# A change to a kernel

A Trainium2 kernel in Tile. Each change is traced through the code before it is run; then its result is given, and at the end why.

## The inputs

From the reference program:

~~~python
kernel_name = 'mk_cond_seq_d2_seqx_r4_2b03b8'
~~~

The reference program's inputs, by name, type and shape:

~~~text
x: float32 [32, 64, 512]
pos_BxS: int32 [32, 64]
cond_2048: float32 [32, 512]
L0_cond_ln1_w: float32 [512]
L0_cond_ln1_tw: float32 [512, 512]
L0_cond_ln2_w: float32 [512]
L0_cond_ln2_tw: float32 [512, 512]
L0_cond_Wq: float32 [512, 512]
L0_cond_Wk: float32 [64, 512]
L0_cond_Wv: float32 [64, 512]
L0_cond_Wo: float32 [512, 512]
L0_cond_Wg: float32 [2048, 512]
L0_cond_Wu: float32 [2048, 512]
L0_cond_Wd: float32 [512, 2048]
L1_cond_W_ada: float32 [1024, 512]
L1_cond_b_ada: float32 [1024]
L1_cond_Wq: float32 [512, 512]
L1_cond_Wkd: float32 [128, 512]
L1_cond_Wku: float32 [128, 128]
L1_cond_Wvu: float32 [128, 128]
L1_cond_Wo: float32 [512, 512]
~~~

## The kernel

This version passes the check below.

~~~python
from contextlib import ExitStack
import numpy as np
import concourse.bass as bass
import concourse.tile as tile
from concourse import mybir
from concourse._compat import with_exitstack
from concourse.masks import make_identity
F32 = mybir.dt.float32
I32 = mybir.dt.int32
AF = mybir.ActivationFunctionType
ALU = mybir.AluOpType
AX = mybir.AxisListType
PSUM = bass.MemoryType.PSUM
P = 128
B, S, D = 32, 64, 512
T = B * S
KC = D // P
UT = 256
US = UT // S
NU = T // UT
GT = 512
NG = T // GT
FF = 2048
NF = FF // P
HD0, HALF0 = 64, 32
HD1, HALF1 = 32, 16
NKV1 = 4
LAT = 128
EPS0, EPS1 = 1e-6, 1e-5
INV_FREQ0 = (
    1.0, 0.7498942, 0.56234133, 0.4216965, 0.31622776, 0.23713736,
    0.17782794, 0.13335215, 0.1, 0.074989416, 0.05623413, 0.04216965,
    0.03162278, 0.023713736, 0.017782794, 0.013335215, 0.01, 0.0074989423,
    0.0056234132, 0.004216965, 0.0031622779, 0.0023713738, 0.0017782794, 0.0013335214,
    0.001, 0.0007498942, 0.0005623413, 0.0004216965, 0.0003162278, 0.00023713738,
    0.00017782794, 0.00013335215,
)
TURN = (0.15911865234375, 3.628432750701904e-05, 6.4192136051133275e-09, 1.4247115856860781e-12)
ROUND = 12582912.0
TWO_PI = float(np.nextafter(np.float32(2 * np.pi), np.float32(0)))
C_COND, C_VECS, C_CS1, C_MASK, C_FREQ = 0, KC * B, KC * B + 16, KC * B + 16 + 2 * S, KC * B + 20 + 2 * S
C_ALL = C_FREQ + 1
class Job:
    def __init__(self, pieces, total=1.0, rank=0):
        self.pieces, self.total, self.rank = pieces, total, rank
        self.done, self.ready = 0.0, 0.0
class Order:
    def __init__(self):
        self.now = 0.0
    def run(self, jobs, until=None, width=99):
        waiting = [j for j in jobs if j.rank > 0]
        live = [j for j in jobs if j.rank <= 0]
        while True:
            while waiting and sum(j.rank > 0 for j in live) < width:
                live.append(waiting.pop(0))
            if not live or (until is not None and until not in live):
                return live + waiting
            able = [j for j in live if j.ready <= self.now] or [min(live, key=lambda j: j.ready)]
            job = min(able, key=lambda j: (max(j.rank, 0), j.done / j.total))
            self.now = max(self.now, job.ready)
            got = next(job.pieces, None)
            if got is None:
                live.remove(job)
                continue
            cost, latency = got
            self.now += cost
            job.done += cost
            job.ready = self.now + latency
@with_exitstack
def two_blocks(ctx: ExitStack, tc: tile.TileContext, a: dict, out: bass.AP):
    nc = tc.nc
    const = ctx.enter_context(tc.tile_pool(name="const", bufs=1))
    wk = ctx.enter_context(tc.tile_pool(name="wk", bufs=2))
    psum = ctx.enter_context(tc.tile_pool(name="psum", bufs=2, space=PSUM))
    BANKS = {"at": 2, "gu": 2, "acc": 4}
    def bank(tag, name):
        return psum.tile([P, 512], F32, tag=tag, name=name, bufs=BANKS[tag])
    homes = {"now": ("at",), "n": 0}
    def abank(name):
        tags = homes["now"]
        homes["n"] += 1
        return bank(tags[homes["n"] % len(tags)], name)
    def fixed(tag, shape, dtype=F32):
        return const.tile(shape, dtype, tag=tag, name=tag)
    def work(tag, shape, name, bufs=2):
        return wk.tile(shape, F32, tag=tag, name=name, bufs=bufs)
    ident = fixed("ident", [P, P])
    make_identity(nc, ident)
    ones = fixed("ones", [P, P])
    nc.gpsimd.memset(ones, 1.0 / D)
    spread = fixed("spread", [P, US, P])
    nc.gpsimd.memset(spread, 0.0)
    for q in range(US):
        rows = slice(q * HALF0, (q + 1) * HALF0)
        block = ident[rows, rows].unsqueeze(1).to_broadcast([HALF0, 4, HALF0])
        nc.gpsimd.tensor_copy(spread[rows, q].rearrange("p (q f) -> p q f", f=HALF0), block)
    sign_of = fixed("sign_of", [P, 1])
    nc.vector.memset(sign_of[:64], 1.0)
    nc.vector.memset(sign_of[64:], -1.0)
    eps0 = fixed("eps0", [P, 1])
    nc.gpsimd.memset(eps0, EPS0)
    eps1 = fixed("eps1", [P, 1])
    nc.gpsimd.memset(eps1, EPS1)
    small = fixed("small", [P, C_ALL])
    nc.sync.dma_start(small, a["small"])
    condT = small[:, C_COND:C_VECS].rearrange("p (k b) -> p k b", b=B)
    vecs = small[:, C_VECS:C_CS1]
    cs1 = small[:, C_CS1:C_MASK].rearrange("p (w s) -> p w s", s=S)
    kmask = small[:, C_MASK:C_FREQ]
    freq = small[:, C_FREQ:C_ALL]
    kblk0 = [fixed(f"kblk0{i}", [P, US, 2, S]) for i in range(2)]
    vblk0 = [fixed(f"vblk0{i}", [P, US, 2, S]) for i in range(2)]
    vblk1 = [fixed(f"vblk1{i}", [P, US, 2, 2 * HD1]) for i in range(2)]
    s0a = fixed("s0a", [P, KC, B])
    s0b = fixed("s0b", [P, KC, B])
    s1 = fixed("s1", [P, KC, B])
    t1 = fixed("t1", [P, KC, B])
    angle = fixed("angle", [P, 2, NU * S])
    wqkv = fixed("wqkv", [P, KC, 640])
    wo0 = fixed("wo0", [P, KC, D])
    wq1 = fixed("wq1", [P, KC, D])
    wkd = fixed("wkd", [P, KC, LAT])
    wkv1 = fixed("wkv1", [P, 2, P])
    wo1 = fixed("wo1", [P, KC, D])
    x_units = {}
    XB = NU - 1
    def load_x(u):
        xt = work("x", [P, KC, UT], f"x_{u}", XB)
        nc.sync.dma_start(xt, a["x"][u])
        x_units[u] = xt
    MW = 4
    chunks = {}
    def load_chunks(upto):
        for j in range(len(chunks), min(upto, NG * NF)):
            t = work("mw", [P, 3, 512], f"mw_{j}", MW)
            nc.sync.dma_start(t, a["wmlp"][j % NF])
            chunks[j] = t
    mods = []
    def load_mod(i):
        if i < 2:
            t = work("h2", [P, KC, D], f"mod_{i}", 2)
            nc.sync.dma_start(t, a["mod"][i])
            mods.append([t[:, :, c * P : (c + 1) * P] for c in range(KC)])
            return
        mods.append([])
        for j in range(2):
            t = work("mw", [P, KC, D // 2], f"mod_{i}_{j}", MW)
            nc.sync.dma_start(t, a["mod"][i][:, :, j * 256 : (j + 1) * 256])
            mods[i] += [t[:, :, c * P : (c + 1) * P] for c in range(2)]
    load_mod(0)
    load_x(0)
    posi = work("pT", [P, GT], "posi", 3).bitcast(I32)
    nc.sync.dma_start(posi, a["pos"])
    nc.sync.dma_start(wqkv, a["wqkv"])
    load_x(1)
    load_mod(1)
    nc.sync.dma_start(wo0, a["wo0"])
    load_mod(2)
    load_mod(3)
    load_x(2)
    load_x(3)
    def modulation(i):
        dst = (s0a, s0b, s1, t1)[i]
        ps = abank(f"ps_mod{i}")
        for k in range(KC):
            for c in range(KC):
                nc.tensor.matmul(
                    ps[c * B : (c + 1) * B, :P],
                    condT[:, k, :],
                    mods[i][c][:, k, :],
                    start=(k == 0),
                    stop=(k == KC - 1),
                )
        rows = work("latT", [P, UT], f"rows_{i}", 1)[:, :P]
        nc.vector.tensor_copy(rows, ps[:, :P])
        yield 1.2, 0.5
        pt = abank(f"pt_mod{i}")
        nc.tensor.transpose(pt[:, :P], rows, ident)
        got = pt[:, :P].rearrange("p (c b) -> p c b", b=B)
        v = vecs[:, KC * i : KC * (i + 1)].unsqueeze(2).to_broadcast([P, KC, B])
        if i < 2:
            nc.vector.scalar_tensor_tensor(dst, got, 1.0, v, ALU.add, ALU.mult)
        elif i == 2:
            nc.vector.scalar_tensor_tensor(dst, got, 1.0, v, ALU.add, ALU.add)
        else:
            nc.vector.tensor_tensor(dst, got, v, ALU.add)
        yield 0.1, 0.0
    def angles(u0, u1):
        cols = slice(u0 * S, u1 * S)
        def room(tag, name, bufs):
            return work(tag, [P, 512], f"{name}_{u0}", bufs)[:, : (u1 - u0) * S]
        posf, sign = room("u", "posf", 2), room("v", "sign", 2)
        ang, lo, hi, prod = (room("p", n, 4) for n in ("ang", "lo", "hi", "prod"))
        acc, rnd = angle[:, 0, cols], angle[:, 1, cols]
        nc.vector.tensor_copy(posf, posi[:, cols])
        nc.vector.tensor_scalar(sign, posf, 0.0, None, ALU.is_ge)
        nc.vector.tensor_scalar(sign, sign, 2.0, -1.0, ALU.mult, ALU.add)
        nc.vector.tensor_tensor(posf, posf, sign, ALU.mult)
        nc.vector.tensor_scalar(ang, posf, freq, None, ALU.mult)
        nc.vector.scalar_tensor_tensor(lo, ang, 4097.0, ang, ALU.mult, ALU.subtract)
        nc.vector.scalar_tensor_tensor(hi, ang, 4097.0, lo, ALU.mult, ALU.subtract)
        nc.vector.tensor_tensor(lo, ang, hi, ALU.subtract)
        def fraction(dst, src):
            nc.vector.tensor_scalar(rnd, src, ROUND, ROUND, ALU.add, ALU.subtract)
            nc.vector.tensor_tensor(dst, src, rnd, ALU.subtract)
        first = True
        for piece, turn in ((hi, 0), (hi, 1), (lo, 0), (hi, 2), (lo, 1)):
            nc.vector.tensor_scalar(prod, piece, TURN[turn], None, ALU.mult)
            if first:
                fraction(acc, prod)
                first = False
            else:
                fraction(prod, prod)
                nc.vector.tensor_tensor(acc, acc, prod, ALU.add)
        nc.vector.scalar_tensor_tensor(acc, lo, TURN[2], acc, ALU.mult, ALU.add)
        nc.vector.scalar_tensor_tensor(acc, ang, TURN[3], acc, ALU.mult, ALU.add)
        fraction(prod, acc)
        nc.vector.tensor_scalar(lo, prod, 0.25, None, ALU.add)
        fraction(hi, lo)
        nc.scalar.activation(acc, hi, AF.Sin, scale=TWO_PI)
        nc.scalar.activation(rnd, prod, AF.Sin, scale=TWO_PI)
        nc.vector.tensor_tensor(rnd, rnd, sign, ALU.mult)
    def tables(u, r):
        ps = abank(f"tab_{u}").rearrange("p (i b s) -> p i b s", i=2, s=S)
        for b in range(US):
            nc.tensor.matmul(
                ps[:, :, b], spread[:, b], angle[:, :, u * S : (u + 1) * S], start=True, stop=True
            )
        cs = work("cs", [P, 2, UT], f"cs_{u}", 2)
        cos, sin = cs[:, 0], cs[:, 1]
        ps = ps.rearrange("p i b s -> p i (b s)")
        nc.vector.tensor_tensor(cos, ps[:, 0], r, ALU.mult)
        nc.vector.scalar_tensor_tensor(sin, ps[:, 1], sign_of, r, ALU.mult, ALU.mult)
        return cos, sin
    def per_seq(s, u):
        return s[:, :, US * u : US * (u + 1)].unsqueeze(3).to_broadcast([P, KC, US, S])
    def by_seq(ap):
        return ap.rearrange("p c (b s) -> p c b s", s=S)
    def all_chunks(row):
        return row.unsqueeze(1).to_broadcast([P, KC, UT])
    RING = {"h": 4, "p": 4, "pT": 3, "sq": 1, "latT": 1, "kr": 1}
    def space(room, tag, columns, name):
        if room is not None and tag in room:
            return room[tag].pop(0)[:, :columns]
        return work(tag, [P, columns], f"{name}", RING.get(tag, 2))
    def mean_of(t, lean, name):
        if lean:
            ps = abank(name)
            for k in range(KC):
                nc.tensor.matmul(ps[:, :UT], ones, t[:, k], start=(k == 0), stop=(k == KC - 1))
        else:
            nc.gpsimd.tensor_tensor(t[:, 0:2], t[:, 0:2], t[:, 2:4], ALU.add)
            nc.gpsimd.tensor_tensor(t[:, 0], t[:, 0], t[:, 1], ALU.add)
            yield 0.0, 3.5
            ps = abank(name)
            nc.tensor.matmul(ps[:, :UT], ones, t[:, 0], start=True, stop=True)
        return ps[:, :UT]
    def inverse_root(mean, eps, r):
        nc.scalar.activation(r, mean, AF.Sqrt, bias=eps)
        nc.vector.reciprocal(r, r)
    def rms(u, s, h, lean, name):
        x = x_units[u]
        sq = work("h" if lean else "sq", [P, KC, UT], f"sq_{name}", 4 if lean else 1)
        nc.scalar.activation(sq, x, AF.Square)
        if lean:
            c = KC // 2
            for e, part in ((nc.vector, slice(0, c)), (nc.gpsimd, slice(c, KC))):
                to = h[:, part].rearrange("p c (b s) -> p c b s", s=S)
                of = x[:, part].rearrange("p c (b s) -> p c b s", s=S)
                by = s[:, part, US * u : US * (u + 1)].unsqueeze(3).to_broadcast([P, c, US, S])
                e.tensor_tensor(to, of, by, ALU.mult)
            yield 0.0, 1.5
        else:
            nc.gpsimd.tensor_tensor(by_seq(h), by_seq(x), per_seq(s, u), ALU.mult)
        ps = yield from mean_of(sq, lean, f"ms_{name}")
        r = work("r", [P, UT], f"r_{name}", 2)
        inverse_root(ps, eps0, r)
        return r
    def project(ps, w, cols, h):
        for k in range(KC):
            nc.tensor.matmul(ps, w[:, k, cols], h[:, k, :], start=(k == 0), stop=(k == KC - 1))
    def rotate(dst, src, cos, sin, shape, name, room=None):
        rows = dst.shape[0]
        half = rows // 2
        lo, hi = slice(0, half), slice(half, rows)
        u, v = (space(room, tag, 512, f"{tag}_{name}") for tag in "uv")
        def cut(t, r):
            t = t[r, : shape[1] * shape[2]]
            return t.rearrange("p (c t) -> p c t", t=shape[2])
        every = slice(0, rows)
        nc.vector.tensor_tensor(cut(u, every), src[every], cos, ALU.mult)
        nc.vector.tensor_tensor(cut(v, lo), src[hi], sin[hi], ALU.mult)
        nc.vector.tensor_tensor(cut(v, hi), src[lo], sin[lo], ALU.mult)
        nc.gpsimd.tensor_tensor(dst, cut(u, every), cut(v, every), ALU.add)
    def softmax(sc, scale, name, p):
        heads = [P, 8, S]
        s3 = sc.rearrange("p (h k) -> p h k", k=S)
        mx = work("mx", [P, 8], f"mx_{name}", 3)
        nc.vector.tensor_reduce(mx, s3, AX.X, ALU.max)
        p3 = p.rearrange("p (h k) -> p h k", k=S)
        nc.vector.tensor_tensor(p3, s3, mx.unsqueeze(2).to_broadcast(heads), ALU.subtract)
        nc.scalar.activation(p, p, AF.Exp, scale=scale)
        sm = work("sm", [P, 8], f"sm_{name}", 3)
        nc.vector.tensor_reduce(sm, p3, AX.X, ALU.add)
        nc.vector.reciprocal(sm, sm)
        nc.gpsimd.tensor_tensor(p3, p3, sm.unsqueeze(2).to_broadcast(heads), ALU.mult)
        return p
    def turned(p, name, pT):
        pp = abank(f"pp_{name}").rearrange("p (c t) -> p c t", c=KC)
        for c in range(KC):
            nc.tensor.transpose(pp[:, c, :], p[:, c * P : (c + 1) * P], ident)
        nc.scalar.copy(pT, pp.rearrange("p c t -> p (c t)"))
        return pT
    def output(u, cT, w, name):
        x = x_units[u]
        for h in range(2):
            po = abank(f"po_{name}_{h}").rearrange("p (c t) -> p c t", c=2)
            for c in range(2):
                o = 2 * h + c
                project(po[:, c], w, slice(o * P, (o + 1) * P), cT)
            nc.vector.tensor_tensor(x[:, 2 * h : 2 * h + 2], x[:, 2 * h : 2 * h + 2], po, ALU.add)
            yield 3.4, 0.0
    h2s = {}
    def attention0(u, lean=False, early=None):
        g = u // 2
        half = slice((u % 2) * UT, (u % 2 + 1) * UT)
        kb, vb = kblk0[u % 2], vblk0[u % 2]
        h = work("h", [P, KC, UT], f"h0_{u}", 4)
        norm = rms(u, s0a, h, lean, f"a{u}")
        yield next(norm)
        if early:
            early()
        r = yield from norm
        cos, sin = tables(u, r)
        yield 1.0, 0.0
        qT = work("qT", [P, KC, UT], f"qT0_{u}", 2)
        def query(i):
            q = abank(f"q0_{u}_{i}").rearrange("p (c t) -> p c t", c=2)
            for c in range(2):
                project(q[:, c], wqkv, slice((2 * i + c) * P, (2 * i + c + 1) * P), h)
            two = [P, 2, UT]
            rotate(
                qT[:, 2 * i : 2 * i + 2],
                q,
                cos.unsqueeze(1).to_broadcast(two),
                sin.unsqueeze(1).to_broadcast(two),
                two,
                f"q0_{u}_{i}",
            )
        query(0)
        yield 3.4, 0.0
        kv = abank(f"kv0_{u}")
        project(kv[:, :UT], wqkv, slice(D, D + P), h)
        ku = work("u", [P, 512], f"ku_{u}")[:HD0, :UT]
        kw = work("v", [P, 512], f"kw_{u}")[:HD0, :UT]
        a_, b_ = slice(0, HALF0), slice(HALF0, HD0)
        nc.vector.tensor_tensor(ku, kv[:HD0, :UT], cos[:HD0], ALU.mult)
        nc.vector.tensor_tensor(kw[a_], kv[b_, :UT], sin[HD0 : HD0 + HALF0], ALU.mult)
        nc.vector.tensor_tensor(kw[b_], kv[a_, :UT], sin[a_], ALU.mult)
        vT = work("vT", [P, US, 2, S], f"vT_{u}", 1)
        twice = [HD0, US, 2, S]
        nc.vector.tensor_tensor(
            vT[HD0:],
            kv[HD0:, :UT].rearrange("p (b s) -> p b s", s=S).unsqueeze(2).to_broadcast(twice),
            r[HD0:].rearrange("p (b s) -> p b s", s=S).unsqueeze(2).to_broadcast(twice),
            ALU.mult,
        )
        for i, part in enumerate((a_, b_)):
            for hh in range(2):
                to = slice((2 * i + hh) * HALF0, (2 * i + hh + 1) * HALF0)
                ins = [t[part].rearrange("p (b s) -> p b s", s=S) for t in (ku, kw)]
                nc.vector.tensor_tensor(kb[to, :, hh, :], *ins, ALU.add)
        yield 1.7, 0.0
        query(1)
        yield 3.4, 0.0
        vt = abank(f"vt_{u}").rearrange("p (b d) -> p b d", d=P)
        for b in range(US):
            nc.tensor.transpose(vt[:, b, :HD0], vT[HD0:, b].rearrange("p r s -> p (r s)"), ident[HD0:, HD0:])
        for i in range(2):
            rows = slice(i * S, (i + 1) * S)
            nc.scalar.copy(vb[rows, :, i, :], vt[rows, :, :HD0])
        yield 0.3, 4.5
        ps = []
        for t in range(2):
            sc = abank(f"sc0_{u}_{t}")
            for c in range(KC):
                for b in range(2):
                    rows = slice(b * S, (b + 1) * S)
                    cols = slice((2 * t + b) * S, (2 * t + b + 1) * S)
                    nc.tensor.matmul(
                        sc[rows, c * P : (c + 1) * P],
                        qT[:, c, cols],
                        kb[:, 2 * t + b].rearrange("p h k -> p (h k)"),
                        start=True,
                        stop=True,
                    )
            ps.append(softmax(sc, HD0**-0.5, f"0_{u}_{t}", space(None, "p", 512, f"p0_{u}_{t}")))
            yield 1.0, 5.0 * t
        cT = work("h", [P, KC, UT], f"cT0_{u}", 4)
        for t in range(2):
            pT = turned(ps[t], f"0_{u}_{t}", space(None, "pT", 512, f"pT0_{u}_{t}")).rearrange("p (c t) -> p c t", c=KC)
            yield 0.5, 1.2
            cx = abank(f"cx0_{u}_{t}").rearrange("p (b c s) -> p b c s", b=2, c=KC)
            for b in range(2):
                nc.tensor.matmul(
                    cx[:, b],
                    vb[:, 2 * t + b].rearrange("p r d -> p (r d)"),
                    pT[:, :, b * S : (b + 1) * S],
                    start=True,
                    stop=True,
                )
            to = cT[:, :, t * P : (t + 1) * P].rearrange("p c (b s) -> p b c s", s=S)
            for b in range(2):
                nc.scalar.copy(to[:, b], cx[:, b])
            yield 0.9, 1.5 * t
        yield from output(u, cT, wo0, f"0_{u}")
        if u % 2 == 0:
            h2s[g] = work("h2", [P, KC, GT], f"h2_{g}", 2)
        h = h2s[g][:, :, half]
        r = yield from rms(u, s0b, h, lean, f"b{u}")
        nc.vector.tensor_tensor(h, h, all_chunks(r), ALU.mult)
        yield 0.43, 0.0
    def attention1(u, room=None):
        vb = room["vb"] if room else vblk1[u % 2]
        x = x_units[u]
        lean = room is not None
        def tile4(tag, name):
            return space(room, tag, KC * UT, name).rearrange("p (c t) -> p c t", t=UT)
        h = tile4("h", f"h1_{u}")
        if lean:
            mean = yield from mean_of(x, True, f"mean_{u}")
        else:
            sums = tile4("sq", f"sum_{u}")
            nc.gpsimd.tensor_tensor(sums[:, 0:2], x[:, 0:2], x[:, 2:4], ALU.add)
            nc.gpsimd.tensor_tensor(sums[:, 0], sums[:, 0], sums[:, 1], ALU.add)
            yield 0.0, 3.5
            mean = abank(f"mean_{u}")[:, :UT]
            nc.tensor.matmul(mean, ones, sums[:, 0], start=True, stop=True)
        nc.vector.tensor_tensor(h, x, all_chunks(mean), ALU.subtract)
        sq = tile4("sq", f"sq1_{u}")
        nc.scalar.activation(sq, h, AF.Square)
        nc.gpsimd.tensor_tensor(by_seq(h), by_seq(h), per_seq(s1, u), ALU.mult)
        yield 0.43, 3.0
        var = yield from mean_of(sq, lean, f"var_{u}")
        r = space(room, "r", UT, f"r_c{u}")
        inverse_root(var, eps1, r)
        nc.vector.tensor_tensor(h, h, all_chunks(r), ALU.mult)
        nc.gpsimd.tensor_tensor(by_seq(h), by_seq(h), per_seq(t1, u), ALU.add)
        yield 0.43, 5.5
        lat = abank(f"lat_{u}")
        project(lat[:, :UT], wkd, slice(0, LAT), h)
        latT = space(room, "latT", UT, f"latT_{u}")
        nc.scalar.copy(latT, lat[:, :UT])
        yield 1.7, 0.0
        qT = tile4("qT", f"qT1_{u}")
        cos, sin = cs1[:, 0, :], cs1[:, 1, :]
        def query(i):
            q = abank(f"q1_{u}_{i}")
            for c in range(2):
                project(q[:, c * UT : (c + 1) * UT], wq1, slice((2 * i + c) * P, (2 * i + c + 1) * P), h)
            many = [P, 2 * US, S]
            rotate(
                qT[:, 2 * i : 2 * i + 2].rearrange("p c (b s) -> p (c b) s", s=S),
                q.rearrange("p (c s) -> p c s", s=S),
                cos.unsqueeze(1).to_broadcast(many),
                sin.unsqueeze(1).to_broadcast(many),
                many,
                f"q1_{u}_{i}",
                room,
            )
        query(0)
        yield 3.4, 0.0
        kv = abank(f"kv1_{u}")
        nc.tensor.matmul(kv[:, :UT], wkv1[:, 0], latT, start=True, stop=True)
        for t in range(2):
            nc.tensor.matmul(
                kv[:, UT + t * P : UT + (t + 1) * P], latT[:, t * P : (t + 1) * P], wkv1[:, 1], start=True, stop=True
            )
        kr = space(room, "kr", UT, f"kr_{u}").rearrange("p (b s) -> p b s", s=S)
        few = [P, US, S]
        rotate(
            kr,
            kv[:, :UT].rearrange("p (b s) -> p b s", s=S),
            cos.unsqueeze(1).to_broadcast(few),
            sin.unsqueeze(1).to_broadcast(few),
            few,
            f"k1_{u}",
            room,
        )
        kb = space(room, "kb1", KC * UT, f"kb1_{u}").rearrange("p (b g s) -> p b g s", b=US, g=NKV1)
        wide = [P, US, NKV1, S]
        mask = kmask.unsqueeze(1).unsqueeze(3).to_broadcast(wide)
        nc.gpsimd.tensor_tensor(kb, kr.unsqueeze(2).to_broadcast(wide), mask, ALU.mult)
        for t in range(2):
            for b in range(2):
                v = kv[b * S : (b + 1) * S, UT + t * P : UT + (t + 1) * P]
                v = v.rearrange("p (m r d) -> p m r d", m=2, r=2)
                for r in range(2):
                    nc.scalar.copy(
                        vb[r * S : (r + 1) * S, 2 * t + b, :, r * HD1 : (r + 1) * HD1], v[:, :, r, :]
                    )
        yield 0.9, 0.0
        query(1)
        yield 3.4, 4.5
        cT = tile4("h", f"cT1_{u}")
        for t in range(2):
            ps = []
            for h_ in range(2):
                sc = abank(f"sc1_{u}_{t}_{h_}")
                for j in range(2):
                    for b in range(2):
                        cols = slice((2 * t + b) * S, (2 * t + b + 1) * S)
                        nc.tensor.matmul(
                            sc[b * S : (b + 1) * S, j * 256 : (j + 1) * 256],
                            qT[:, 2 * h_ + j, cols],
                            kb[:, 2 * t + b].rearrange("p g k -> p (g k)"),
                            start=True,
                            stop=True,
                        )
                ps.append(softmax(sc, HD1**-0.5, f"1_{u}_{t}_{h_}", space(room, "p", 512, f"p1_{u}_{t}_{h_}")))
                yield 1.0, 5.0 * h_
            pTs = []
            for h_ in range(2):
                pT = turned(ps[h_], f"1_{u}_{t}_{h_}", space(room, "pT", 512, f"pT1_{u}_{t}_{h_}"))
                pTs.append(pT.rearrange("p (j m t) -> p j m t", j=2, m=2))
                yield 0.5, 1.2 * h_
            cx = abank(f"cx1_{u}_{t}").rearrange("p (b c s) -> p b c s", b=2, c=KC)
            for h_ in range(2):
                for b in range(2):
                    for m in range(2):
                        nc.tensor.matmul(
                            cx[m * S : (m + 1) * S, b, 2 * h_ : 2 * h_ + 2, :],
                            vb[:, 2 * t + b, m, :],
                            pTs[h_][:, :, m, b * S : (b + 1) * S],
                            start=True,
                            stop=True,
                        )
            to = cT[:, :, t * P : (t + 1) * P].rearrange("p c (b s) -> p b c s", s=S)
            for b in range(2):
                nc.scalar.copy(to[:, b], cx[:, b])
            yield 1.0, 1.5 * t
        yield from output(u, cT, wo1, f"1_{u}")
        nc.sync.dma_start(out[u], x)
    def mlp(g):
        h = h2s[g]
        accs = [bank("acc", f"down_{g}_{c}") for c in range(KC)]
        def down(f, act):
            w = chunks[g * NF + f][:, 2]
            for c in range(KC):
                nc.tensor.matmul(accs[c], w[:, c * P : (c + 1) * P], act, start=(f == 0), stop=(f == NF - 1))
            load_chunks(g * NF + f + 1 + MW)
        before = None
        for f in range(NF):
            w = chunks[g * NF + f]
            gate, up = bank("gu", f"gate_{g}_{f}"), bank("gu", f"up_{g}_{f}")
            for ps, i in ((gate, 0), (up, 1)):
                for k in range(KC):
                    nc.tensor.matmul(
                        ps, w[:, i, k * P : (k + 1) * P], h[:, k, :], start=(k == 0), stop=(k == KC - 1)
                    )
                if i == 0:
                    sg = work("sg", [P, GT], f"sg_{g}_{f}", 2)
                    nc.scalar.activation(sg, gate, AF.Silu)
                yield 3.4, 0.0
            act = work("act", [P, GT], f"act_{g}_{f}", 3)
            nc.vector.tensor_tensor(act, sg, up, ALU.mult)
            if before is not None:
                down(*before)
                yield 3.4, 0.0
            before = f, act
        down(*before)
        for i in range(2):
            x = x_units[2 * g + i]
            for c in range(KC):
                nc.vector.tensor_tensor(x[:, c], x[:, c], accs[c][:, i * UT : (i + 1) * UT], ALU.add)
        yield 3.4, 0.0
    A0, A1, M = 21.0, 24.0, 164.0
    order = Order()
    def first(u, rank=0):
        return Job(attention0(u), A0, rank)
    def second(u, rank=0):
        return Job(attention1(u), A1, rank)
    def other_mods():
        for i in range(1, 4):
            yield from modulation(i)
    def after(*jobs):
        for j in jobs:
            yield from j
    def early():
        angles(0, 2)
        for z in (kblk0[0], vblk0[0], kblk0[1], vblk0[1], *vblk1):
            nc.gpsimd.memset(z, 0.0)
    homes["now"] = ("at", "gu", "acc", "acc")
    for _ in modulation(0):
        pass
    head = [
        Job(attention0(0, True, early), A0, 1),
        Job(attention0(1, True), A0, 2),
        Job(other_mods(), 5.4, 3),
    ]
    order.run(head)
    load_chunks(MW)
    for w, key in ((wq1, "wq1"), (wkd, "wkd"), (wkv1, "wkv1"), (wo1, "wo1")):
        nc.sync.dma_start(w, a[key])
    for u in range(4, XB):
        load_x(u)
    homes["now"] = ("at",)
    angles(2, NU)
    held = {0: (), 1: (0,), 2: (1, 2), 3: (3, 4)}
    for g in range(NG):
        if g == 2:
            load_x(7)
        jobs = [Job(mlp(g), M)]
        if g + 1 < NG:
            jobs.append(Job(after(attention0(2 * g + 2), attention0(2 * g + 3)), 2 * A0))
        if held[g]:
            jobs.append(Job(after(*(attention1(u) for u in held[g])), len(held[g]) * A1))
        order.run(jobs)
    homes["now"] = ("at", "gu", "acc", "acc")
    def own(i, vb):
        big = [work("mw", [P, 1536], f"own_mw{i}_{j}", MW) for j in range(2)]
        eight = work("h2", [P, 2048], f"own_h2{i}", 2)
        p = [eight[:, j * 512 : (j + 1) * 512] for j in range(4)]
        sq = big[1][:, :1024]
        return {
            "vb": vb,
            "h": [big[0][:, :1024], sq],
            "sq": [sq],
            "latT": [big[0][:, 1024:1280]],
            "kr": [big[0][:, 1280:]],
            "u": [big[1][:, 1024:]] * 3,
            "v": [work("act", [P, 512], f"own_v{i}", 3)] * 3,
            "p": p[:2] * 2,
            "pT": p[2:] * 2,
        }
    nc.gpsimd.memset(vblk0[0], 0.0)
    rooms = [{"vb": vblk1[1]}, own(0, vblk1[0]), own(1, vblk0[0])]
    for tag, ring, cols in (("qT", "h", 1024), ("kb1", "h", 1024), ("r", "sg", UT)):
        rooms[2][tag] = [work(ring, [P, cols], f"own_{tag}", RING.get(ring, 2))]
    tail = [Job(attention1(5 + i, room), A1, 1 + i) for i, room in enumerate(rooms)]
    order.run(tail, width=3)
def _lay(w):
    return np.ascontiguousarray(w.T.reshape(-1, P, w.shape[0]).transpose(1, 0, 2))
def _column(v):
    return v.reshape(-1, P).T
def kernel(**inputs):
    import concourse.bacc as bacc
    from concourse.bass_utils import run_bass_kernel_spmd as run
    i = {k: np.asarray(v) for k, v in inputs.items()}
    wq0 = i["L0_cond_Wq"].reshape(4, 2, 2, HALF0, D).transpose(0, 2, 1, 3, 4).reshape(D, D)
    wq1 = i["L1_cond_Wq"].reshape(NKV1, 4, 2, HALF1, D).transpose(1, 2, 0, 3, 4).reshape(D, D)
    wku = i["L1_cond_Wku"].reshape(NKV1, 2, HALF1, LAT).transpose(1, 0, 2, 3).reshape(P, LAT)
    wo1 = i["L1_cond_Wo"].reshape(D, NKV1, 4, HD1).transpose(0, 2, 1, 3).reshape(D, D)
    f1 = 1.0 / 10000.0 ** (np.arange(0, HD1, 2) / HD1)
    e1 = f1[np.arange(P) % HALF1][:, None] * np.arange(S)[None, :]
    sign = np.where(np.arange(P) < 64, 1.0, -1.0)[:, None]
    cs1 = np.concatenate([np.cos(e1), sign * np.sin(e1)], 1).astype(np.float32)
    mask = (np.arange(P)[:, None] % 64 // HALF1 == np.arange(NKV1)).astype(np.float32)
    freq = np.tile(np.array(INV_FREQ0, np.float32), 4)[:, None]
    lay_mod = np.concatenate([_lay(i[k]) for k in ("L0_cond_ln1_tw", "L0_cond_ln2_tw", "L1_cond_W_ada")], 2)
    by_unit = i["x"].reshape(NU, UT, KC, P).transpose(0, 3, 2, 1)
    wg, wu = (_lay(i[k]).reshape(P, KC, NF, P).transpose(2, 0, 1, 3) for k in ("L0_cond_Wg", "L0_cond_Wu"))
    wd = i["L0_cond_Wd"].T.reshape(NF, P, D)
    arrays = {
        "x": np.ascontiguousarray(by_unit),
        "pos": np.repeat(i["pos_BxS"].reshape(NU, US, S).transpose(1, 0, 2).reshape(US, 1, GT), HALF0, 1).reshape(P, GT),
        "small": np.concatenate(
            [
                _lay(i["cond_2048"]).reshape(P, KC * B),
                _column(i["L0_cond_ln1_w"]),
                _column(i["L0_cond_ln2_w"]),
                _column(i["L1_cond_b_ada"]),
                cs1,
                mask,
                freq,
            ],
            1,
        ),
        "mod": np.ascontiguousarray(lay_mod.reshape(P, KC, 4, D).transpose(2, 0, 1, 3)),
        "wqkv": _lay(np.concatenate([wq0, i["L0_cond_Wk"], i["L0_cond_Wv"]], 0)),
        "wo0": _lay(i["L0_cond_Wo"]),
        "wmlp": np.stack([wg.reshape(NF, P, 512), wu.reshape(NF, P, 512), wd], 2),
        "wq1": _lay(wq1),
        "wkd": _lay(i["L1_cond_Wkd"]),
        "wkv1": np.stack([wku.T, i["L1_cond_Wvu"].T], 1),
        "wo1": _lay(wo1),
    }
    arrays = {k: np.ascontiguousarray(v) for k, v in arrays.items()}
    nc = bacc.Bacc("TRN2", target_bir_lowering=False, num_devices=1)
    aps = {
        k: nc.dram_tensor(f"in_{k}", v.shape, mybir.dt.from_np(v.dtype), kind="ExternalInput").ap()
        for k, v in arrays.items()
    }
    out = nc.dram_tensor("out_x", (NU, P, KC, UT), F32, kind="ExternalOutput").ap()
    with tile.TileContext(nc) as tc:
        two_blocks(tc, aps, out)
    r = run(nc, [{f"in_{k}": v for k, v in arrays.items()}], core_ids=[0])
    return r.results[0]["out_x"].transpose(0, 3, 2, 1).reshape(B, S, D)
~~~

## The check

Each version is built for the chip and then run in the instruction-level simulator with its race detector on. The run must end, and the outputs must be finite and agree with the reference within bounds. A version can fail by a data race, a semaphore race, a deadlock, NaN or inf, wrong values, a read of memory that it has not written, or a refusal by the build. The simulator fills memory that was never written with NaN and refuses most reads of bytes that still belong to an earlier tile. Tile gives a tile its slot at its first write; tiles of one tag take their slots in the order in which the code first writes them, while other ready work may be reordered; a deadlock over slots is found when the kernel is built.

## Change 1, to the kernel above

~~~diff
--- before.py
+++ after.py
@@ -311,14 +311,17 @@
             nc.tensor.transpose(pp[:, c, :], p[:, c * P : (c + 1) * P], ident)
         nc.scalar.copy(pT, pp.rearrange("p c t -> p (c t)"))
         return pT
-    def output(u, cT, w, name):
+    def output(u, cT, w, name, last=False):
         x = x_units[u]
         for h in range(2):
             po = abank(f"po_{name}_{h}").rearrange("p (c t) -> p c t", c=2)
             for c in range(2):
                 o = 2 * h + c
                 project(po[:, c], w, slice(o * P, (o + 1) * P), cT)
-            nc.vector.tensor_tensor(x[:, 2 * h : 2 * h + 2], x[:, 2 * h : 2 * h + 2], po, ALU.add)
+            part = slice(2 * h, 2 * h + 2)
+            nc.vector.tensor_tensor(x[:, part], x[:, part], po, ALU.add)
+            if last:
+                nc.sync.dma_start(out[u][:, part], x[:, part])
             yield 3.4, 0.0
     h2s = {}
     def attention0(u, lean=False, early=None):
@@ -423,7 +426,7 @@
     def attention1(u, room=None):
         vb = room["vb"] if room else vblk1[u % 2]
         x = x_units[u]
-        lean = room is not None
+        lean = room is not None and "h" in room
         def tile4(tag, name):
             return space(room, tag, KC * UT, name).rearrange("p (c t) -> p c t", t=UT)
         h = tile4("h", f"h1_{u}")
@@ -503,25 +506,25 @@
         query(1)
         yield 3.4, 4.5
         cT = tile4("h", f"cT1_{u}")
-        for t in range(2):
-            ps = []
-            for h_ in range(2):
-                sc = abank(f"sc1_{u}_{t}_{h_}")
-                for j in range(2):
-                    for b in range(2):
-                        cols = slice((2 * t + b) * S, (2 * t + b + 1) * S)
-                        nc.tensor.matmul(
-                            sc[b * S : (b + 1) * S, j * 256 : (j + 1) * 256],
-                            qT[:, 2 * h_ + j, cols],
-                            kb[:, 2 * t + b].rearrange("p g k -> p (g k)"),
-                            start=True,
-                            stop=True,
-                        )
-                ps.append(softmax(sc, HD1**-0.5, f"1_{u}_{t}_{h_}", space(room, "p", 512, f"p1_{u}_{t}_{h_}")))
-                yield 1.0, 5.0 * h_
+        def scores(t, h_):
+            sc = abank(f"sc1_{u}_{t}_{h_}")
+            for j in range(2):
+                for b in range(2):
+                    cols = slice((2 * t + b) * S, (2 * t + b + 1) * S)
+                    nc.tensor.matmul(
+                        sc[b * S : (b + 1) * S, j * 256 : (j + 1) * 256],
+                        qT[:, 2 * h_ + j, cols],
+                        kb[:, 2 * t + b].rearrange("p g k -> p (g k)"),
+                        start=True,
+                        stop=True,
+                    )
+            name = f"1_{u}_{t}_{h_}"
+            return softmax(sc, HD1**-0.5, name, space(room, "p", 512, f"p{name}"))
+        def context(t, ps):
             pTs = []
             for h_ in range(2):
-                pT = turned(ps[h_], f"1_{u}_{t}_{h_}", space(room, "pT", 512, f"pT1_{u}_{t}_{h_}"))
+                name = f"1_{u}_{t}_{h_}"
+                pT = turned(ps[h_], name, space(room, "pT", 512, f"pT{name}"))
                 pTs.append(pT.rearrange("p (j m t) -> p j m t", j=2, m=2))
                 yield 0.5, 1.2 * h_
             cx = abank(f"cx1_{u}_{t}").rearrange("p (b c s) -> p b c s", b=2, c=KC)
@@ -539,8 +542,17 @@
             for b in range(2):
                 nc.scalar.copy(to[:, b], cx[:, b])
             yield 1.0, 1.5 * t
-        yield from output(u, cT, wo1, f"1_{u}")
-        nc.sync.dma_start(out[u], x)
+        ps = []
+        for t in range(2):
+            for h_ in range(2):
+                ps.append(scores(t, h_))
+                yield 1.0, 0.0 if lean and not t else 5.0 * h_
+            if not lean:
+                yield from context(t, ps[-2:])
+        if lean:
+            yield from context(0, ps[:2])
+            yield from context(1, ps[2:])
+        yield from output(u, cT, wo1, f"1_{u}", True)
     def mlp(g):
         h = h2s[g]
         accs = [bank("acc", f"down_{g}_{c}") for c in range(KC)]
@@ -590,55 +602,62 @@
         angles(0, 2)
         for z in (kblk0[0], vblk0[0], kblk0[1], vblk0[1], *vblk1):
             nc.gpsimd.memset(z, 0.0)
-    homes["now"] = ("at", "gu", "acc", "acc")
+    everywhere = ("at", "gu", "acc", "acc")
+    homes["now"] = everywhere
     for _ in modulation(0):
         pass
-    head = [
-        Job(attention0(0, True, early), A0, 1),
-        Job(attention0(1, True), A0, 2),
-        Job(other_mods(), 5.4, 3),
-    ]
-    order.run(head)
+    head = [Job(attention0(u, True, early if u == 0 else None), A0, 1 + u) for u in range(2)]
+    rest = order.run([*head, Job(other_mods(), 5.4, 3)], until=head[0])
     load_chunks(MW)
     for w, key in ((wq1, "wq1"), (wkd, "wkd"), (wkv1, "wkv1"), (wo1, "wo1")):
         nc.sync.dma_start(w, a[key])
     for u in range(4, XB):
         load_x(u)
+    def pair(g):
+        for u in (2 * g, 2 * g + 1):
+            yield from attention0(u, early=(lambda: angles(u, u + 2)) if u % 2 == 0 else None)
+    pairs = [Job(pair(g), 2 * A0, 4) for g in range(1, NG)]
+    rest = order.run([*rest, pairs[0]], until=head[1])
     homes["now"] = ("at",)
-    angles(2, NU)
-    held = {0: (), 1: (0,), 2: (1, 2), 3: (3, 4)}
     for g in range(NG):
         if g == 2:
             load_x(7)
-        jobs = [Job(mlp(g), M)]
+        now = Job(mlp(g), M)
+        jobs = [*rest, now]
         if g + 1 < NG:
-            jobs.append(Job(after(attention0(2 * g + 2), attention0(2 * g + 3)), 2 * A0))
-        if held[g]:
-            jobs.append(Job(after(*(attention1(u) for u in held[g])), len(held[g]) * A1))
-        order.run(jobs)
-    homes["now"] = ("at", "gu", "acc", "acc")
+            if g:
+                jobs.append(pairs[g])
+            pairs[g].rank = 0
+        if g == 1:
+            jobs.append(Job(attention1(0), A1))
+        elif g == 2:
+            jobs.append(Job(after(attention1(1), attention1(2)), 2 * A1))
+        elif g == 3:
+            chain = after(attention1(3), attention1(4), attention1(5, {"vb": vblk1[1]}))
+            jobs.append(Job(chain, 2.5 * A1))
+        rest = order.run(jobs, until=now)
+    homes["now"] = everywhere
     def own(i, vb):
         big = [work("mw", [P, 1536], f"own_mw{i}_{j}", MW) for j in range(2)]
         eight = work("h2", [P, 2048], f"own_h2{i}", 2)
-        p = [eight[:, j * 512 : (j + 1) * 512] for j in range(4)]
         sq = big[1][:, :1024]
+        u, v = big[1][:, 1024:], work("act", [P, 512], f"own_v{i}", 3)
         return {
             "vb": vb,
             "h": [big[0][:, :1024], sq],
             "sq": [sq],
             "latT": [big[0][:, 1024:1280]],
             "kr": [big[0][:, 1280:]],
-            "u": [big[1][:, 1024:]] * 3,
-            "v": [work("act", [P, 512], f"own_v{i}", 3)] * 3,
-            "p": p[:2] * 2,
-            "pT": p[2:] * 2,
+            "u": [u] * 3,
+            "v": [v] * 3,
+            "p": [eight[:, j * 512 : (j + 1) * 512] for j in range(4)],
+            "pT": [u, v] * 2,
         }
     nc.gpsimd.memset(vblk0[0], 0.0)
-    rooms = [{"vb": vblk1[1]}, own(0, vblk1[0]), own(1, vblk0[0])]
+    rooms = [own(0, vblk1[0]), own(1, vblk0[0])]
     for tag, ring, cols in (("qT", "h", 1024), ("kb1", "h", 1024), ("r", "sg", UT)):
-        rooms[2][tag] = [work(ring, [P, cols], f"own_{tag}", RING.get(ring, 2))]
-    tail = [Job(attention1(5 + i, room), A1, 1 + i) for i, room in enumerate(rooms)]
-    order.run(tail, width=3)
+        rooms[1][tag] = [work(ring, [P, cols], f"own_{tag}", RING.get(ring, 2))]
+    order.run([*rest, *(Job(attention1(6 + i, room), A1, 1 + i) for i, room in enumerate(rooms))])
 def _lay(w):
     return np.ascontiguousarray(w.T.reshape(-1, P, w.shape[0]).transpose(1, 0, 2))
 def _column(v):
~~~

### Trace

1. Hunks in order.
 - `output` gains `last`: one DMA per half of `x` to `out[u][:, part]`, [P,2,256] on both sides.
 - `attention1`: `lean` now needs `"h" in room`; scores and context become helpers. Lean units run four scores, then two contexts.
 - Head: `order.run(..., until=head[0])`, then `until=head[1]` with `pairs[0]` added. The angles are computed per pair through `early`.
 - Group loop: `order.run(jobs, until=now)` and `rest` carried on, where the old code ran all jobs to the end. This touches rings h2 (2), p (4), pT (3), and banks at/gu/acc.
 - `own`: four p pieces, pT made from `u` and `v`. Unit 5 moves into the group 3 chain.

2. Output halves. `x[:, part]` is added by VectorE and then read by the DMA, in the same tile, and the two halves cover all four chunks. This closes.

3. Own rooms. Lean pops: "h" twice (two entries), "sq" once, "u" and "v" three times each (query 0, kr, query 1), "p" four times (four entries), "pT" four times (`[u, v] * 2`). `u` is `big[1][:, 1024:]`, 512 columns. Its last rotate precedes the first `turned`, and the views share tracked tiles. `pT` of t=1 overwrites `u` after cx of t=0 has been emitted. Closed by `"pT": [u, v] * 2`. Room `{"vb": vblk1[1]}` has no "h", so every other tag falls to `work`.

4. Do angles, which need all four p slots, meet a live p tile? Hand run of the head: H0 ends at about 40.7, with H1 after its first `turned`. In the second run H1 emits cx0 and its second `turned` (ready 43.3), pair(1) emits its first piece (ready 45.6), H1 emits cx1 (ready 45.7), and then pair(1) calls `angles(2, 4)`. Both p tiles of H1 already have their transposes emitted, so nothing is held. In groups 1 and 2 the call comes at ratio 0, before the new `attention1` reaches scores. `lambda: angles(u, u + 2)` runs while `u` is unchanged. This closes.

5. Does each pair finish before the MLP that reads it? The pick is `key=lambda j: (max(j.rank, 0), j.done / j.total)`, and `pairs[g].rank = 0`. MLP cost: f=0 gives 6.8, f=1..15 give 10.2 each (153), the last yield 3.4, total 163.2. With M = 164 its ratio at exhaustion is 0.995. Every MLP latency is 0.0, so it is always able.

6. Pair cost per unit before the closing norm: 1.0+3.4+1.7+3.4+0.3+2.0+0.5+0.9+0.5+0.9+6.8 = 21.4; the last piece adds 0.43, giving 21.83. For the second unit, after `output`, done = 21.83+21.4 = 43.23 and the total is 42. Ratio 1.029. What remains is `r = yield from rms(u, s0b, h, ...)` and `nc.vector.tensor_tensor(h, h, all_chunks(r), ALU.mult)`.

7. At that point the MLP has ratio at most 0.995 and is always picked before 1.029. Its `next` gives None, it is removed, and `until not in live` returns. The second unit's norm is therefore not emitted in group 0. The old code without `until` drained it.

8. Group 1 starts with jobs [pair(1) at 1.029, mlp(1) at 0, pair(2) at 0, attention1(0) at 0]. The minimum is mlp(1). It emits `w[:, i, ...], h[:, k, :]` over 512 columns of `h2s[1]`. Unit 2 wrote columns 0..255; columns 256..511 have no writer yet. That is a read of unwritten tile bytes, if a simulation is reached.

9. When is the leftover emitted? Its ratio stays 1.029, above 0.995, through groups 1, 2 and 3, since each of those stops at its own MLP. The same sum holds for pair(2) and pair(3). All three tails are emitted only in the final `order.run([*rest, ...])`.

10. Consequence for ring h2, bufs 2, in order mod_0, mod_1, h2_0, h2_1, h2_2, h2_3. h2_0 frees for h2_2. h2_3 is first written by unit 6's norm in group 2 and needs h2_1 or h2_2 released. The last accesses of those two are the tails of pair(1) and pair(2), in the final run. So mlp(3) waits on h2_3, and through it its gate, up and `down_3` banks wait.

11. Can the tails run while mlp(3) waits? Each needs an `abank` for `ms_b`. Count of banks before the final run: 8 for modulation, 8×15−3 = 117 for attention0, 90 for units 0..4, 6 for unit 5 up to query 1 (56.98/60 = 0.950 lets query 1 in; then 60.38/60 = 1.006). Total 221. The next two take indices 222 and 223, both "acc", ordered after mlp(3)'s four acc tiles.

12. If unit 5's chain is ready (1.006, then 1.023, both below 1.029), its two scores take 222 and 223. The tails then emit their gpsimd sums with latency 3.5, and during that time rank 1 `attention1(6)` emits `mean_of(x, True, ...)` on index 224, an "at" bank. That matmul needs x_6 after mlp(3)'s final add. Later "at" tiles must be first written after it. If the chain is not ready, `attention1(6)` and `attention1(7)` can take the two acc indices instead. In both orders `ms_b3` and `ms_b5` stand behind a bank that waits on mlp(3).

13. Cycle: mlp(3) → slot for h2_3 → multiply in the tail of pair(1) or pair(2) → its `ms_b` bank → a bank first written by, or after, mlp(3). Reordering other ready work does not break it, because the slot order within a tag is fixed.

14. Ranking: the cut-off norm produces both an unwritten read in mlp(1) and a slot cycle. The cycle is found when the kernel is built, before any simulated read, so a deadlock is forecast first. The unwritten read is the fallback if the bank order came out differently from the count.

Verdict before the run: it deadlocks (chance of passing: 4 in 100).

### Result

The version deadlocked.

~~~text
DeadlockException: Deadlock detected!
Tile h2_3_2794 (needed by I-2797, InstTensorTensor from kernel.py::274) is waiting for a slot of tag 'h2' of pool 'wk' (bufs=2); all of that tag's slots are held by h2_1_988, h2_2_1790.
Tile r_c2_2883 (needed by I-2884, InstActivation from kernel.py::259) is waiting for a slot of tag 'r' of pool 'wk' (bufs=2); all of that tag's slots are held by r_a7_2844, r_b6_2822.
Tile mw_52_3377 (needed by I-3378, InstDMACopy from kernel.py::136) is waiting for a slot of tag 'mw' of pool 'wk' (bufs=4); all of that tag's slots are held by mw_48_3175, mw_49_3250, mw_50_3302, mw_51_3319.
If the tiles on a line above must be live at the same time, raise bufs= for their tag or give some of them another tag.
  line 714, in kernel: with tile.TileContext(nc) as tc:
~~~

## Trying a fix

Steps 7, 10 and 13 found this: `h2_3` lacks a slot because `h2_1` and `h2_2` await norm tails emitted only in the final run. The `r` and `mw` lines likely follow from it. The repair must finish `pairs[g]` before the next `mlp`.

~~~diff
--- before.py
+++ after.py
@@ -637,4 +637,6 @@
             jobs.append(Job(chain, 2.5 * A1))
         rest = order.run(jobs, until=now)
+        if g + 1 < NG:
+            rest = order.run(rest, until=pairs[g])
     homes["now"] = everywhere
     def own(i, vb):
~~~

Each pair now writes both halves of its `h2` tile before `mlp(g + 1)` reads it, so `h2_1` can be released for `h2_3`. The chains beside it have emitted all their code at ratio 1.044, and unit 5 still carries over from group 3. The remaining risk is in what the deadlock hid: the final phase with `own` rooms, or `posi` keeping one of three `pT` slots until group 2. The message names no `pT` tile, which weighs for a pass. Chance of passing: 85 in 100.

The patched version passed the check.

The pass confirms that draining `pairs[g]` before the next group lets the build finish, and that the final phase and the `pT` ring hold in this order; the patched version was not run on a chip. The patch cures the fault. It gives up no overlap between the closing norm and `mlp(g + 1)`, because `mlp(g + 1)` reads what the closing norm writes. Raising the pair total just far enough to bring 43.23 under the MLP's 0.995 would not serve. With 43.5, in group 0, the norm's first piece is emitted only once the MLP stands at 163.2; its latency of 3.5 then lets the MLP end before the closing multiply is emitted.

## Why change 1 failed

The deciding rule comes from the check's text and the message: slots of one tag go in code order, and each is held until the last access, wherever the code emits it. Before the change, `order.run(jobs)` without `until` drained every job of a group, so no norm could be left behind.

The message shows a shorter link than the one through PSUM banks. `r_b6` feeds the multiply into `h2_3`, so it stays held while that tile has no slot, and `r_c2` waits behind it. The left-over norms write their own `r` tiles after `r_c2` under the same tag, which likely closes the cycle without `mlp(3)`.

On a chip. The build stops while the instructions are being ordered, so no program exists and nothing reaches a chip.

The trace in hindsight. Steps 5 to 10 decided it: 163.2/164 = 0.995 against 43.23/42 = 1.029, then the tile held out by the pair of holders that the message prints. The recounts of 15 and 18 banks per unit and the total of 221 also hold. Steps 11 to 13 close the cycle through PSUM banks, which the message does not name; the trace never counted the `r` ring. The bank route is not refuted. The second fault, step 8's read by `mlp(1)` of columns 256..511 before their writer, was not reached, since the build stopped first; the patched version drains `pairs[g]` before the next MLP and does not have it.

To carry over. When a cost-driven emitter gains an early stop on one job, compare that job's ratio when it runs out with the ratio that every producer the next stage reads has before its last pieces. A ratio is the sum of the costs yielded so far over the declared total. Ranks and latencies count too: a producer with the lower ratio is still cut off if it is not ready when the stopping job ends. Then check which ring slots a left-over tail keeps held.
